# A change to a kernel

A Trainium2 kernel in raw Bass. Each change is traced through the code before it is run; then its result is given, and at the end why.

## The kernel

This version passes the check below. Parts that the changes do not touch are left out, as marked.

~~~python
from contextlib import ExitStack
import numpy as np
import concourse.bass as bass
from concourse import mybir
ALU = mybir.AluOpType
ACT = mybir.ActivationFunctionType
AX = mybir.AxisListType
F32 = mybir.dt.float32
BF16 = mybir.dt.bfloat16
F16 = mybir.dt.float16
F32R = mybir.dt.float32r
U8 = mybir.dt.uint8
U32 = mybir.dt.uint32
P = 128
NB = 16
D = 256
DC = D // P
H = 16
HD = D // H
HC = H // DC
GB = 4
NG = NB // GB
GT = GB * P
# ... lines 24 to 26 left out
        self.eng, self.sem, self.n, self.base = eng, sem, 0, None
    def sig(self, ins):
        self.n += 1
        ins.then_inc(self.sem, 1)
        return ins
    def wait(self):
        self.eng.wait_ge(self.sem, self.n if self.base is None else self.base + self.n)
    def do(self, ins):
        self.sig(ins)
        self.wait()
    def enter(self, var, per, start=0):
        self.before, self.per, self.n = self.n, per, 0
        self.base = var * per + (self.before - start * per)
    def leave(self, times):
        assert self.n == self.per, (self.n, self.per)
        self.n, self.base = self.before + times * self.per, None
def past(eng, sem, value):
    if not (isinstance(value, int) and value <= 0):
        eng.wait_ge(sem, value)
# ... lines 46 to 48 left out
    def sb(self, name, shape, dt=F32):
        return self.ctx.enter_context(self.nc.sbuf_tensor(f"{self.tag}_{name}", shape, dt))
    def ps(self, name, shape, dt=F32):
        return self.ctx.enter_context(self.nc.psum_tensor(f"{self.tag}_{name}", shape, dt))
    def sem(self, name):
        self.sems.append(self.nc.alloc_semaphore(name=f"{self.tag}_{name}"))
        return self.sems[-1]
# ... lines 56 to 64 left out
def all_row_stats(nc, dve, step, G, st6, batches=range(NB), rows=None):
    rows = G.x if rows is None else rows
    for b in batches:
        ins = nc.vector.bn_stats(out=st6[:, b * 6:(b + 1) * 6], in_=rows[:, b * D:(b + 1) * D])
    step.do(ins)
    for b in batches:
        ins = nc.vector.bn_aggr(out=G.mv[:, b * 2:b * 2 + 2], in_=st6[:, b * 6:(b + 1) * 6])
    step.do(ins)
class Loads(Region):
# ... lines 74 to 76 left out
        for name, shape, dt, src in parts:
# ... lines 78 to 80 left out
    def count(self):
        return 16 * len(self.loads)
# ... lines 83 to 95 left out
    G.ready[tag] = L
    G.ahead = G.ahead + L.loads
# ... lines 98 to 101 left out
        held, G.held = G.held[::-1], []
# ... lines 103 to 107 left out
def early_inverse(nc, G, dve, head_ready, inverse_ready):
    dve.wait_ge(head_ready, 1)
    nc.vector.reciprocal(G.rstd[:, 0:HEAD], G.std[:, 0:HEAD]).then_inc(inverse_ready, 1)
def late_roots(nc, G, std_ready):
    nc.scalar.activation(G.std[:, HEAD:], variances(G)[:, HEAD:], ACT.Sqrt, bias=G.neg1e5[:, 0:1]).then_inc(std_ready, 1)
def late_inverse(nc, G, dve, step, std_ready):
    dve.wait_ge(std_ready, 1)
    step.do(nc.vector.reciprocal(G.rstd[:, HEAD:], G.std[:, HEAD:]))
def means(G):
    return G.mv[:, :].rearrange("p (b k) -> p k b", k=2)[:, 0, :]
def variances(G):
# ... lines 119 to 125 stand in the diff
    def _(sp):
        for g in range(NG):
            sp.dma_start(G.x[:, g * GB * D:(g + 1) * GB * D].rearrange("p (b d) -> p b d", b=GB),
                         A["x"][g * GB:(g + 1) * GB].rearrange("b p d -> p b d")).then_inc(s_load[g], 16)
# ... lines 130 to 143 stand in the diff
        step.sig(nc.gpsimd.memset(G.neg_upper[:, :], 0.0))
        step.sig(nc.gpsimd.memset(G.neg1e5[:, :], LN_EPS))
        step.do(nc.gpsimd.memset(G.ones_row[:, :], 1.0))
        step.sig(nc.gpsimd.affine_select(out=G.ident[:, :], in_=G.ident[:, :], compare_op=ALU.not_equal, fill=1.0,
                                         base=0, pattern=[[-1, P]], channel_multiplier=1))
        step.sig(nc.gpsimd.affine_select(out=G.triu[:, :], in_=G.triu[:, :], compare_op=ALU.is_ge, fill=0.0,
                                         base=0, pattern=[[1, P]], channel_multiplier=-1))
        step.sig(nc.gpsimd.affine_select(out=G.neg_upper[:, :], in_=G.neg_upper[:, :], compare_op=ALU.is_ge,
                                         fill=-1e30, base=0, pattern=[[-1, P]], channel_multiplier=1))
        step.do(nc.gpsimd.affine_select(out=G.headmask[:, :], in_=G.headmask[:, :], compare_op=ALU.is_ge, fill=0.0,
                                        base=0, pattern=[[-HD, HC]], channel_multiplier=1))
        step.do(nc.gpsimd.affine_select(out=G.headmask[:, :], in_=G.headmask[:, :], compare_op=ALU.is_ge, fill=0.0,
                                        base=HD - 1, pattern=[[HD, HC]], channel_multiplier=-1))
# ... lines 157 to 159 left out
        step = Step(dve, s_step)
# ... lines 161 to 165 left out
    R = Region(nc, "finish")
# ... lines 167 to 178 left out
def transposed_attention(nc, G, A, tag, kind, w, cross=False, out_bias=False):
# ... lines 180 to 187 left out
    G.ahead = []
    R = Region(nc, tag)
    rstd, std = G.rstd, G.std
# ... lines 191 to 195 left out
    xn, xnT = ([R.sb(f"{n}{i}", [P, D]) for i in range(2)] for n in ("xn", "xnT"))
    qk, bd = ([R.sb(f"{n}{i}", [P, 2 * D]) for i in range(2)] for n in ("qk", "bd"))
    V = [R.sb(f"V{i}", [P, 2 * D]) for i in range(4)]
# ... lines 199 to 210 left out
    xn_ready, xt_done, xnT_ready, qk_done, qk_taken, qk_ready, bd_ready = (R.sem(n) for n in (
# ... lines 212 to 216 left out
    s_step, p_step = R.sem("dve_step"), R.sem("pool_step")
# ... lines 218 to 224 left out
        for dst, src, sem in loads:
# ... lines 226 to 230 left out
        step = Step(pool, p_step)
# ... lines 232 to 268 left out
    def _(pe):
# ... lines 270 to 277 left out
        def source(b, c):
# ... lines 279 to 308 left out
        def weigh_values(b):
# ... lines 310 to 316 left out
            for part in range(2):
                for c in range(DC):
                    for e in range(2):
                        for r in range(4):
                            h = 8 * c + 2 * r + e
                            pos = heads(c, r) + e
                            PT = PTa[b % 2] if r < 2 else PTb[b % 2]
# ... lines 324 to 348 left out
    def _(act):
# ... lines 350 to 390 left out
        def square(b, half):
            act.wait_ge((pa_raw, pb_raw)[half], b + 1)
            PT = (PTa, PTb)[half][b % 2][:, :]
# ... lines 394 to 419 left out
        step = Step(dve, s_step)
# ... lines 421 to 498 left out
def softmax_attention(nc, G, A, tag, kind, w, normed="layer", cross=False, biased=False, out_bias=False, saved=None, ahead=()):
# ... lines 500 to 504 left out
    G.ahead = []
# ... lines 506 to 508 left out
        G.ahead = []
    R = Region(nc, tag)
    st6 = R.sb("st6", [P, 6 * NB])
    mask2 = R.sb("mask2", [P, 2])
    xn, xnT, oT = ([R.sb(f"{n}{i}", [P, D]) for i in range(2)] for n in ("xn", "xnT", "oT"))
    qk, bd = ([R.sb(f"{n}{i}", [P, 2 * D]) for i in range(2)] for n in ("qk", "bd"))
    NV = 5
    V = [R.sb(f"V{i}", [P, 2 * D]) for i in range(NV)]
# ... lines 517 to 519 left out
    rstd, std = G.rstd, G.std
# ... lines 521 to 531 left out
        hot, piece = R.sb("hot", [P, 32]), R.sb("piece", [P, 1])
    psS, psT, psXV, psQK, psOY = R.ps("psS", [P, 2048]), R.ps("psT", [P, 512]), R.ps("psXV", [P, 512]), R.ps("psQK", [P, 512]), R.ps("psOY", [P, 512])
    zeroed, masks_ready, std_ready, weights_ready = (R.sem(n) for n in ("values_zeroed", "masks_ready", "std_ready", "weights_ready"))
    saved_ready, ms_ready, root_ready, layer_ready = (R.sem(n) for n in ("saved", "mean_square_ready", "root_ready", "layer_normed"))
    xn_ready, xt_done, xnT_ready, qk_done, q_ready, qk_ready, bd_ready = (R.sem(n) for n in (
        "xn_ready", "xT_done", "xnT_ready", "qk_done", "q_ready", "qk_ready", "bd_ready"))
# ... lines 538 to 540 left out
    s_step, p_step = R.sem("dve_step"), R.sem("pool_step")
# ... lines 542 to 547 left out
        for dst, src, sem in loads:
# ... lines 549 to 552 left out
        step = Step(pool, p_step)
# ... lines 554 to 761 left out
        step = Step(dve, s_step)
# ... lines 763 to 909 left out
def normalised_transpose(nc, G, tag, xT, router=None, logits=None, router_bias=None, loads=(), loaded=None):
    T, NPAIR, NBUF = NB * P, NB // 2, 4
    R = Region(nc, tag)
    rstd = G.rstd
    s_step = R.sem("dve_step")
    xn = [R.sb(f"xn{i}", [P, 2 * D]) for i in range(NBUF)]
    psX = [R.ps(f"psX{i}", [P, 512]) for i in range(NBUF)]
    std_ready = R.sem("std_ready")
    xn_ready, xt_done, xT_ready = R.sem("xn_ready"), R.sem("xT_done"), R.sem("xT_ready")
# ... lines 919 to 936 left out
        step = Step(dve, s_step)
# ... lines 938 to 987 left out
MAXREL = 16
# ... lines 989 to 991 left out
KEY_UNITS = [(s, j) for s in range(3) for j in range(IN3 // P)]
VALUE_TILES = [(s, r0, min(P, NB * SEG[s] - r0)) for s in range(3) for r0 in range(0, NB * SEG[s], P)]
E, F = 8, 512
FC = F // P
WE = 2 * DC * F + FC * D
NT = (2 * NB * P - E) // P + E
def experts(nc, G, A, tag, softmax_router, shared, keys=False, values=()):
    NS = NB if shared else 0
    n_experts = E + (1 if shared else 0)
# ... lines 1001 to 1009 stand in the diff
    rb = R.sb("rb", [P, E]) if tag + "_rbias" in A else None
# ... lines 1011 to 1027 stand in the diff
    work = R.sb("work", [P, 4 * F])
    sg, h = ([work[:, (2 * k + i) * F:(2 * k + i + 1) * F] for i in range(2)] for k in range(2))
    hT = [R.sb(f"hT{i}", [P, F]) for i in range(2)]
    psG, psU, psH, psY = (R.ps(n, [P, 512]) for n in ("psG", "psU", "psH", "psY"))
# ... lines 1032 to 1040 stand in the diff
        "gate_done", "silu_ready", "up_done", "h_ready", "hT_done", "hT_ready", "y_done", "y_ready", "x_ready"))
    y_stored = [R.sem(f"Y{i}_stored") for i in range(NY)]
    fetched = [R.sem(f"results{g}_fetched") for g in range(NG)]
    s_step = R.sem("dve_step")
    if keys:
        wk = [R.sb(f"wk{s}", [P, DC * IN3]) for s in range(3)]
        HU, EARLY = len(KEY_UNITS) // 2, 2 * (NG - 1)
        halves = [(rows_in_out[:, 0:GB * IN3 // 2], work[:, :])[n % 2] if n < EARLY else W[:, (n - EARLY) * GB * IN3 // 2:(n - EARLY + 1) * GB * IN3 // 2]
                  for n in range(2 * NG)]
        units = [(n, s, j) for n in range(2 * NG) for s, j in KEY_UNITS if j // (IN3 // P // 2) == n % 2]
        kw_loaded, kk_done, kk_taken = R.sem("key_weights_loaded"), R.sem("keys_done"), R.sem("keys_taken")
        kk_stored = [R.sem(f"keys{i}_stored") for i in range(2)]
    if values:
        ck = W[:, GB * IN3:2 * GB * IN3] if keys else xn[:, 0:NB * D]
        wv = {g: W[:, 2 * GB * IN3:2 * GB * IN3 + DC * IN3] if keys else xT[:, g * DC * IN3:(g + 1) * DC * IN3] for g in values}
        Vs = [W[:, (3 * keys * GB + i) * IN3:(3 * keys * GB + i + 1) * IN3] for i in range(2)]
        value_tiles = [t for t in VALUE_TILES if t[0] in values]
        vw_loaded, vv_done, vv_taken = (R.sem(n) for n in ("value_weights_loaded", "values_done", "values_taken"))
        vv_stored = [R.sem(f"values{i}_stored") for i in range(2)]
# ... lines 1060 to 1065 stand in the diff
        if rb is not None:
            sp.dma_start(rb[:, :], A[tag + "_rbias"]).then_inc(r_loaded, 16)
        if keys:
            for s, n in enumerate(("", "_ip", "_ap")):
                sp.dma_start(wk[s][:, :], A["l3x_Wk" + n]).then_inc(kw_loaded, 16)
        if shared:
            sp.dma_start(W[:, E * WE:(E + 1) * WE], A[tag + "_w"][E]).then_inc(shared_loaded, 16)
        for e in range(E):
# ... lines 1074 to 1105 stand in the diff
                load_values()
            for n in range(EARLY, 2 * NG):
                store_keys(n)
            for i in range(2):
                sp.wait_ge(kk_stored[i], 16 * NG)
# ... lines 1111 to 1116 left out
        sp.wait_ge(r_loaded, NR)
# ... lines 1118 to 1123 stand in the diff
            sp.wait_ge(fetched[g], 32)
    @block.gpsimd
    def _(pool):
        for e in range(E):
            nc.gpsimd.memset(order[:, e:e + 1], float(E - e)).then_inc(const_ready, 1)
        nc.gpsimd.memset(onesf[:, :], 1.0).then_inc(const_ready, 1)
# ... lines 1130 to 1155 stand in the diff
            for i in range(2):
                r0 = 1 + i * TK + g * GT
                o = (2 * g + i) * GB * D
                nc.gpsimd.dma_start(results[:, o:o + GB * D].rearrange("p (b d) -> p b d", d=D),
                                    G.YT[r0:r0 + GT, :].rearrange("(b p) d -> p b d", p=P)).then_inc(fetched[g], 16)
    @block.tensor
    def _(pe):
# ... lines 1163 to 1165 left out
        def transpose_x(b):
            pe.wait_ge(xn_ready, b + 1)
# ... lines 1168 to 1174 stand in the diff
                pe.wait_ge(r_loaded, NR)
            pe.wait_ge(xT_ready, b + 1)
            for c in range(DC):
                ins = nc.tensor.matmul(psR[:, b * E:(b + 1) * E], xT_of(b, c), rw[:, c * E:(c + 1) * E], start=(c == 0), stop=(c == DC - 1))
# ... lines 1179 to 1184 left out
        def count():
            pe.wait_ge(chosen, 1)
# ... lines 1187 to 1192 stand in the diff
                pe.wait_ge(XT_ready, k - 1)
            for c in range(DC):
                ins = nc.tensor.transpose(psX[k % 2][:, c * P:(c + 1) * P], X[k % NX][:, c * P:(c + 1) * P], G.ident[:, :])
            ins.then_inc(xt2_done, 1)
# ... lines 1197 to 1239 left out
        def key_unit(n):
            half, s, j = units[n]
            g = half // 2
            past(pe, kk_taken, n - 3)
            for c in range(DC):
                o = (c * NB + g * GB) * P
                ins = nc.tensor.matmul((psG, psU, psH, psY)[n % 4][:, 0:GB * SEG[s]], wk[s][:, c * IN3 + j * P:c * IN3 + (j + 1) * P],
                                       G.ctxT[:, o:o + GT].rearrange("p (b k) -> p b k", b=GB)[:, :, SEG0[s]:SEG0[s] + SEG[s]],
                                       start=(c == 0), stop=(c == DC - 1))
# ... lines 1249 to 1259 stand in the diff
            if n == max(NS - 2, 0):
                for k in range(min(2, NT)):
                    if n + k >= NS:
# ... lines 1263 to 1267 left out
            if n >= 1:
# ... lines 1269 to 1274 stand in the diff
                down(n - 1)
        def banks_free():
            pe.wait_ge(sg_ready, NALL)
            pe.wait_ge(h_ready, NALL)
            pe.wait_ge(hT_ready, NALL)
            pe.wait_ge(XT_ready, NT)
            pe.wait_ge(y_ready, NT)
# ... lines 1282 to 1298 left out
    def _(act):
        late_roots(nc, G, std_ready)
        for b in range(NB):
            act.wait_ge(xt_done, b + 1)
# ... lines 1303 to 1308 stand in the diff
            act.wait_ge(g_done, n + 1)
# ... lines 1310 to 1317 left out
        def take_rows(k):
            act.wait_ge(xt2_done, k + 1)
            if k >= 2:
                act.wait_ge(u_done, NS + k - 1)
            nc.scalar.activation(XT[k % 2][:, :], psX[k % 2][:, 0:D], ACT.Copy).then_inc(XT_ready, 1)
        def take_keys(n):
            half, s, j = units[n]
            if n % HU == 0 and half >= 2:
                act.wait_ge(kk_stored[half % 2], 16 * (half // 2))
            act.wait_ge(kk_done, n + 1)
            nc.scalar.activation(halves[half].rearrange("p (b j k) -> p j b k", b=GB, k=P)[:, j % (IN3 // P // 2), :, SEG0[s]:SEG0[s] + SEG[s]],
                                 (psG, psU, psH, psY)[n % 4][:, 0:GB * SEG[s]].rearrange("p (b k) -> p b k", b=GB), ACT.Copy).then_inc(kk_taken, 1)
# ... lines 1330 to 1335 stand in the diff
        if keys:
            act.wait_ge(kk_stored[1], 16 * EARLY // 2)
        for n in range(NALL + 1):
# ... lines 1339 to 1357 left out
    def _(dve):
        step = Step(dve, s_step)
        wide3 = [P, NB, E]
        def by_token(t):
            return t[:, :].rearrange("p (b e) -> p b e", e=E)
        def by_expert(t):
            return t[:, :].rearrange("p (e b) -> p e b", e=E)
        def wide(t):
            return t[:, :].unsqueeze(2).to_broadcast(wide3)
        for b in range(NB):
            if b == HEAD // 2:
# ... lines 1369 to 1383 stand in the diff
        if rb is not None:
            step.do(nc.vector.tensor_tensor(p3, logits, rb[:, :].unsqueeze(1).to_broadcast(wide3), ALU.add))
            logits = p3
        if softmax_router:
            step.do(nc.vector.tensor_reduce(m1[:, :], logits, AX.X, ALU.max))
            nc.vector.tensor_tensor(p3, logits, wide(m1), ALU.subtract).then_inc(shifted, 1)
        else:
            nc.vector.memset(G.pad[:, 4:5], 0.0).then_inc(shifted, 1)
# ... lines 1392 to 1401 left out
        best(by_token(t2), m2, oh2)
        nc.vector.tensor_tensor(hot[:, :], oh1[:, :], oh2[:, :], ALU.add).then_inc(chosen, 1)
        step.do(nc.vector.tensor_tensor(key[:, :], m1[:, :], m2[:, :], ALU.add))
# ... lines 1405 to 1442 stand in the diff
            if n >= 2:
                dve.wait_ge(ht_done, n - 1)
            nc.vector.tensor_tensor(h[n % 2], sg[n % 2], psU[:, :], ALU.mult).then_inc(h_ready, 1)
        def take_y(n):
            dve.wait_ge(y_done, n + 1)
            if n < NS:
                xb = G.x[:, n * D:(n + 1) * D]
                nc.vector.tensor_tensor(xb, xb, psY[:, 0:D], ALU.add).then_inc(x_ready, 1)
            else:
                k = n - NS
# ... lines 1453 to 1468 stand in the diff
            elif n == 0:
                product(0)
# ... lines 1471 to 1484 left out
        step.do(nc.vector.bn_stats(out=st6[:, b * 6:(b + 1) * 6], in_=G.x[:, b * D:(b + 1) * D]))
# ... lines 1486 to 1495 left out
def selective_scan(nc, G, A, saved):
# ... lines 1497 to 1501 left out
    loaded, NL = L.loaded, L.count()
# ... lines 1503 to 1509 stand in the diff
    xn, hT, zg, u = ([R.sb(f"{n}{i}", [P, size]) for i in range(2)] for n, size in (
        ("xn", 2 * D), ("hT", 2 * D), ("zg", 2 * P), ("u", ST * P)))
# ... lines 1512 to 1516 left out
    psX, psZ, psY0, psY1 = (R.ps(n, [P, 512]) for n in ("psX", "psZ", "psY0", "psY1"))
# ... lines 1518 to 1520 left out
    zeroed, aexp_ready, am_ready, ms_ready, root_ready, rrms_ready = (R.sem(n) for n in (
        "zeroed", "aexp_ready", "am_ready", "mean_square_ready", "root_ready", "rrms_ready"))
    xn_ready, xT_done, hT_ready, z_done, z_ready, gate_exp, dt_done, v_ready, abs_ready, exp_ready, log_ready = (R.sem(n) for n in (
        "xn_ready", "xT_done", "hT_ready", "z_done", "z_ready", "gate_exp", "dt_done", "v_ready", "abs_ready", "exp_ready", "log_ready"))
    b_done, u_ready, c_done, scanned, weighted, sum_done, yT_ready, y_done, x_ready = (R.sem(n) for n in (
# ... lines 1526 to 1529 left out
    s_step, p_step = R.sem("dve_step"), R.sem("pool_step")
# ... lines 1531 to 1534 left out
        return half(t, h).rearrange("p (s t) -> p s t", s=HS)
    @block.sync
# ... lines 1537 to 1543 stand in the diff
        step = Step(pool, p_step)
        nc.gpsimd.memset(ab[:, :], 0.0).then_inc(zeroed, 1)
        nc.gpsimd.memset(ones[:, :], 1.0).then_inc(zeroed, 1)
        pool.wait_ge(zeroed, 2)
# ... lines 1548 to 1679 left out
        step = Step(dve, s_step)
# ... lines 1681 to 1758 left out
    R = Region(nc, "l1a")
# ... lines 1760 to 1763 left out
def wide_attention(nc, G, A):
    W = 64
# ... lines 1766 to 1769 left out
    R = Region(nc, "l2a")
# ... lines 1771 to 1774 left out
    xn = [R.sb(f"xn{i}", [P, 2 * D]) for i in range(2)]
    xh, xl = ([R.sb(f"{n}{i}", [P, DC * T2], F32R) for i in range(2)] for n in ("x_high", "x_low"))
    qk = [R.sb(f"qk{i}", [P, IC * 2 * T2]) for i in range(2)]
    V = [R.sb(f"V{i}", [P, IN]) for i in range(2)]
# ... lines 1779 to 1781 left out
    rstd, std, st6 = G.rstd, G.std, R.sb("st6", [P, 6 * NB])
# ... lines 1783 to 1785 left out
    xn_ready, xt_done, xh_ready, xl_ready, c_done, c_even, c_odd = (R.sem(n) for n in (
        "xn_ready", "xT_done", "x_high_ready", "x_low_ready", "qk_done", "qk_even_taken", "qk_odd_taken"))
    s_done, shifted, e_ready, rden_ready, p_ready, pt_done, pt0_ready, pt1_ready = (R.sem(n) for n in (
# ... lines 1789 to 1792 left out
    s_step = R.sem("dve_step")
# ... lines 1794 to 2001 left out
        step = Step(dve, s_step)
# ... lines 2003 to 2094 left out
MAGIC = 1.5 * 2.0 ** 23
# ... lines 2096 to 2103 left out
    R = Region(nc, "l2xf")
    ctx = R.sb("ctx", [P, NB * D])
    w1, w2, b2 = R.sb("w1", [P, DC * F]), R.sb("w2", [P, FC * D]), R.sb("b2", [P, D])
# ... lines 2107 to 2110 left out
    xn, xT, Pn, PT = ring("xn", 2, 2 * D), ring("xT", 2, DC * T2), ring("Pn", 2, T2), ring("PT", 2, T2)
# ... lines 2112 to 2115 left out
    rstd, om, ostd = G.rstd, R.sb("om", [P, 2 * NB]), R.sb("ostd", [P, NB])
# ... lines 2117 to 2124 left out
    xn_ready, xt_done, xT_ready, s_done, max_ready, p_ready, pt_done, pt_ready, ctx_added, o_done, m_ready = (R.sem(n) for n in (
        "xn_ready", "xT_done", "xT_ready", "scores_done", "max_ready", "p_ready", "pT_done", "pT_ready", "context_added", "o_done",
        "memory_read"))
# ... lines 2128 to 2131 left out
    s_step = R.sem("dve_step")
# ... lines 2133 to 2135 left out
    FIRST = {4 * q - 12 if q > 1 else q - 8: q for q in range(NQ)}
# ... lines 2137 to 2153 left out
        for dst, src, sem in G.ahead:
# ... lines 2155 to 2332 left out
        step = Step(dve, s_step)
# ... lines 2334 to 2458 left out
    R = Region(nc, "l3a")
    R.w, R.bias3, R.bias_v = R.sb("w", [P, DC * 5 * D]), R.sb("bias3", [3, 3 * D]), R.sb("bias_v", [P, 2 * D])
    R.wo, R.bo, R.g, R.bt = R.sb("wo", [P, DC * D]), R.sb("bo", [P, D]), R.sb("ln_g", [P, DC]), R.sb("ln_b", [P, DC])
    R.loaded = R.sem("weights_loaded")
    R.loads = [(t[:, :], A["l3a_" + n], R.loaded) for t, n in (
        (R.w, "w"), (R.bias3, "bias3"), (R.bias_v, "bias_v"), (R.wo, "Wo"), (R.bo, "bo"), (R.g, "g"), (R.bt, "b"))]
    R.part = [R.sb(f"part{i}", [3, 3 * D]) for i in range(3)]
    R.partb, R.b3, R.diag = R.sb("partb", [3, 3 * D], BF16), R.sb("b3", [3, 3 * D], BF16), R.sb("diag", [P, P])
    G.l3a, G.ahead = R, R.loads
def add_identity(nc, G, dve, step, i):
    R = G.l3a
# ... lines 2470 to 2475 left out
    R = G.l3a
# ... lines 2477 to 2480 left out
    R = G.l3a
# ... lines 2482 to 2493 left out
    R = G.l3a
# ... lines 2495 to 2498 left out
    xn, xnT, Fq, V, sq, fn = ring("xn", 3, D), ring("xnT", 2, D), ring("F", 4, 3 * D), ring("V", 5, 2 * D), ring("sq", 2, 3 * D), ring("fn", 2, 3 * D)
    qT, s1, OUT, on, oT = ring("qT", 2, D), ring("s1", 2, D), ring("out", 4, D), ring("on", 2, D), ring("oT", 2, D)
    s0, diag, b3 = B.sb("s0", [P, D]), R.diag, R.b3
    ss = B.sb("ss", [P, NB * NH3])
    rstd, om, ostd = G.rstd, B.sb("om", [P, 2 * NB]), B.sb("ostd", [P, NB])
# ... lines 2504 to 2508 left out
    xn_ready, xt_done, xnT_ready, q_done, k_done, v_done, q_taken, k_taken, v_ready = (B.sem(n) for n in (
        "xn_ready", "xT_done", "xnT_ready", "q_done", "k_done", "v_done", "q_taken", "k_taken", "v_ready"))
# ... lines 2511 to 2514 left out
    s_step = B.sem("dve_step")
# ... lines 2516 to 2666 left out
        step = Step(dve, s_step)
# ... lines 2668 to 2761 left out
    R = Region(nc, "l3f_w")
    R.w1q, R.wext, R.wtop, R.sw, R.isw = R.sb("w1q", [P, 2048], BF16), R.sb("wext", [P, 4]), R.sb("wtop", [P, 4]), R.sb("sw", [P, 2]), R.sb("isw", [P, 2])
    R.w = [G.ctxT[:, i * 2048:(i + 1) * 2048] for i in range(2)]
    R.w2q = G.ctxT[:, 0:1024].bitcast(BF16)
    R.loaded, R.wext_ready, R.wtop_ready, R.sw_ready, R.step = (R.sem(n) for n in (
        "w1_loaded", "ranges_ready", "tops_ready", "scales_ready", "pool_step"))
# ... lines 2768 to 2809 left out
    def count(table, n):
        sem = table[n % FC]
        return sem, sum(table[m % FC] is sem for m in range(n + 1))
# ... lines 2813 to 3060 left out
def stream_attention(nc, G, A):
# ... lines 3062 to 3083 left out
    K, V = [R.sb(f"K{i}", [P, IN]) for i in range(2)], [R.sb(f"V{i}", [P, IN]) for i in range(2)]
# ... lines 3085 to 3087 left out
    PT = [R.sb(f"PT{i}", [P, HH * P]) for i in range(2)]
# ... lines 3089 to 3340 left out
    def _(pool):
# ... lines 3342 to 3353 left out
        step.do(nc.gpsimd.affine_select(out=inside[:, :], in_=inside[:, :], compare_op=ALU.is_ge, fill=0.0,
                                        base=S0 - 2 + MAXREL, pattern=[[-1, BAND]], channel_multiplier=-1))
# ... lines 3356 to 3402 left out
    def _(dve):
# ... lines 3404 to 3427 left out
        def subtract(n):
# ... lines 3429 to 3572 left out
def row(a):
# ... lines 3574 to 3601 left out
def program(nc, A):
    G = Shared()
    with ExitStack() as ctx:
        def sb(name, shape, dt=F32):
            return ctx.enter_context(nc.sbuf_tensor(name, shape, dt))
# ... lines 3607 to 3613 left out
        G.neg1e5 = sb("ln_eps", [P, 1])
        G.halves = sb("halves", [P, 1])
# ... lines 3616 to 3625 stand in the diff
        G.CD = nc.dram_tensor("cumulative_rows", (2, 64 + RROWS * (H // 2) * P), F32, kind="Internal").ap()
        G.context_loaded = nc.alloc_semaphore(name="context_loaded")
        G.ready, G.held, G.ahead = {}, [], []
# ... lines 3629 to 3647 left out
~~~

## The check

Each version is built for the chip and then run in the instruction-level simulator with its race detector on. The run must end, and the outputs must be finite and agree with the reference within bounds. A version can fail by a data race, a semaphore race, a deadlock, NaN or inf, wrong values, a read of memory that it has not written, or a refusal by the build. The simulator fills memory that was never written with NaN and refuses most reads of bytes that still belong to an earlier tile.

## Change 1, to the kernel above

~~~diff
--- before.py
+++ after.py
@@ -119,7 +119,7 @@
     return G.mv[:, :].rearrange("p (b k) -> p k b", k=2)[:, 1, :]
 def setup(nc, G, A):
     R = Region(nc, "setup")
-    s_load, s_step, s_pool, s_zero = [R.sem(f"x{g}_loaded") for g in range(NG)], R.sem("dve_step"), R.sem("pool_step"), R.sem("zeros_ready")
+    s_load, s_step, s_pool = [R.sem(f"x{g}_loaded") for g in range(NG)], R.sem("dve_step"), R.sem("pool_step")
     st6 = R.sb("st6", [P, 6 * NB])
     block = R.block()
     @block.sync
@@ -130,14 +130,12 @@
         for dst, src, sem in G.ahead:
             sp.dma_start(dst, src).then_inc(sem, 16)
         sp.dma_start(G.ctxT[:, :], A["ctxT"]).then_inc(G.context_loaded, 16)
-        sp.wait_ge(s_zero, 1)
-        sp.dma_start(G.XS.rearrange("(t p) d -> p t d", p=P), G.zeros[:, :].unsqueeze(1).to_broadcast([P, NT, D + 1])).then_inc(G.xs_zeroed, 16)
         if not G.ahead:
             sp.wait_ge(G.context_loaded, 16)
     @block.gpsimd
     def _(pool):
         step = Step(pool, s_pool)
-        nc.gpsimd.memset(G.zeros[:, :], 0.0).then_inc(s_zero, 1)
+        step.sig(nc.gpsimd.memset(G.zeros[:, :], 0.0))
         step.sig(nc.gpsimd.memset(G.ident[:, :], 0.0))
         step.sig(nc.gpsimd.memset(G.triu[:, :], 1.0))
         step.sig(nc.gpsimd.memset(G.headmask[:, :], 1.0))
@@ -1001,9 +999,7 @@
     TK = NB * P
     R = Region(nc, tag)
     W = R.sb("W", [P, n_experts * WE])
-    D1 = D + 1
-    xn = R.sb("xn", [P, NB * D1])
-    ids = xn[:, :].rearrange("p (b d) -> p b d", d=D1)[:, :, D]
+    xn = R.sb("xn", [P, NB * D])
     NXT = NB if shared else 2
     xT = R.sb("xT", [P, NXT * D])
     rw = R.sb("rw", [P, DC * E])
@@ -1011,17 +1007,23 @@
     rstd = G.rstd
     prob, t1, t2, oh1, oh2, hot, slot, first, counts = (R.sb(n, [P, NB * E]) for n in (
         "prob", "t1", "t2", "oh1", "oh2", "hot", "slot", "first", "counts"))
-    m1, m2, key, w1, w2, s1, s2 = (R.sb(n, [P, NB]) for n in ("m1", "m2", "key", "w1", "w2", "s1", "s2"))
-    row1, row2 = R.sb("row1", [P, NB], U32), R.sb("row2", [P, NB], U32)
+    m1, m2, key, w1, w2 = (R.sb(n, [P, NB]) for n in ("m1", "m2", "key", "w1", "w2"))
+    NC = 2 * NB
+    slots, tile_at = R.sb("slots", [P, NC]), R.sb("tile_at", [P, NC])
+    tile_of, place_of, choice_no = (R.sb(n, [P, NC], BF16) for n in ("tile_of", "place_of", "choice_no"))
+    place_no, tile_no = R.sb("place_no", [P, P], BF16), R.sb("tile_no", [P, NT], BF16)
+    row_no, held, entry, source = R.sb("row_no", [P, 1]), R.sb("held", [P, NT]), R.sb("entry", [P, NT]), R.sb("source", [P, NT], U32)
     order, tiles, ends, base = (R.sb(n, [P, E]) for n in ("order", "tiles", "ends", "base"))
     cum, full, past_end = R.sb("cum", [P, 64]), R.sb("full", [P, E * NB]), R.sb("past_end", [P, NT * (E - 1)])
     which, offset = R.sb("which", [P, NT]), R.sb("offset", [P, NT], mybir.dt.int32)
     onesf = R.sb("ones", [P, P])
     st6 = R.sb("st6", [P, 6 * NB])
     NX, NY = 4, 4
-    rows_in_out = R.sb("rows_in_out", [P, NX * D1 + NY * D])
-    X = [rows_in_out[:, i * D1:(i + 1) * D1] for i in range(NX)]
-    Y = [rows_in_out[:, NX * D1 + i * D:NX * D1 + (i + 1) * D] for i in range(NY)]
+    rows_in_out = R.sb("rows_in_out", [P, (NX + NY) * D])
+    X = [rows_in_out[:, i * D:(i + 1) * D] for i in range(NX)]
+    Y = [rows_in_out[:, (NX + i) * D:(NX + i + 1) * D] for i in range(NY)]
+    scratch = xn[:, :].bitcast(BF16)
+    places, marks, in_tile = scratch[:, 0:NC * P], scratch[:, NC * P:NC * (P + 2 * NT)], scratch[:, NC * (P + 2 * NT):NC * (P + 3 * NT)]
     dest, spare, below = R.sb("dest", [P, NT], U32), R.sb("spare", [P, NT]), R.sb("below", [P, 1])
     results = W[:, 2 * NB * D * (2 if keys else 1):2 * NB * D * (3 if keys else 2)]
     XT = [R.sb(f"XT{i}", [P, D]) for i in range(2)]
@@ -1032,9 +1034,9 @@
     psX, psR, psC = [R.ps(f"psX{i}", [P, 512]) for i in range(2)], R.ps("psR", [P, 512]), R.ps("psC", [P, 512])
     r_loaded, w_loaded, shared_loaded = R.sem("router_loaded"), R.sem("weights_loaded"), R.sem("shared_weights_loaded")
     std_ready, xn_ready, xt_done, xT_ready, r_done = (R.sem(n) for n in ("std_ready", "xn_ready", "xT_done", "xT_ready", "router_done"))
-    const_ready, shifted, e_ready, chosen, c_done, rows_ready, offset_ready = (R.sem(n) for n in (
-        "constants_ready", "logits_shifted", "prob_ready", "chosen", "counts_done", "rows_ready", "offsets_ready"))
-    scattered, ids_ready, second_ids, dest_ready = [R.sem(f"rows_scattered{i}") for i in range(2)], R.sem("ids_ready"), R.sem("second_ids_ready"), R.sem("destinations_ready")
+    const_ready, shifted, e_ready, chosen, c_done, offset_ready = (R.sem(n) for n in (
+        "constants_ready", "logits_shifted", "prob_ready", "chosen", "counts_done", "offsets_ready"))
+    rows_stored, marked, table_done, indices_ready = (R.sem(n) for n in ("rows_stored", "slots_marked", "slot_table_done", "indices_ready"))
     x_loaded = [R.sem(f"X{i}_loaded") for i in range(NX)]
     xt2_done, XT_ready = R.sem("XT_done"), R.sem("XT_ready")
     g_done, sg_ready, u_done, h_ready, ht_done, hT_ready, y_done, y_ready, x_ready = (R.sem(n) for n in (
@@ -1060,6 +1062,8 @@
     block = R.block()
     NR = 16 * (2 if rb is not None else 1)
     NALL = NS + NT
+    def key_half(n):
+        return G.KD[n // 2].rearrange("p (b h m) -> p b h m", b=GB, h=2)[:, :, n % 2, :]
     @block.sync
     def _(sp):
         sp.dma_start(rw[:, :], A[tag + "_router"]).then_inc(r_loaded, 16)
@@ -1074,32 +1078,17 @@
             sp.dma_start(W[:, e * WE:(e + 1) * WE], A[tag + "_w"][e]).then_inc(w_loaded, 16)
         def store_keys(n):
             sp.wait_ge(kk_taken, (n + 1) * HU)
-            half = G.KD[n // 2].rearrange("p (b h m) -> p b h m", b=GB, h=2)[:, :, n % 2, :]
+            half = key_half(n)
             sp.dma_start(half, halves[n].rearrange("p (b m) -> p b m", b=GB)).then_inc(kk_stored[n % 2], 16)
         def load_values():
             sp.dma_start(ck[:, :], A["ctx_packed"]).then_inc(vw_loaded, 16)
             for g in values:
                 sp.dma_start(wv[g], A["l3x_Wv" + ("", "_ip", "_ap")[g]]).then_inc(vw_loaded, 16)
-        if keys:
-            for n in range(EARLY):
-                store_keys(n)
-        for i in range(2):
-            sp.wait_ge(scattered[i], 16 * NB)
-        if keys:
-            sp.wait_ge(kk_stored[0], 16 * EARLY // 2)
-        def load(k):
-            if k >= NX:
-                sp.wait_ge(xt2_done, k - NX + 1)
-                sp.wait_ge(dest_ready, k - NX + 1)
-            sp.dma_start(X[k % NX][:, :], G.XS[k * P:(k + 1) * P, :]).then_inc(x_loaded[k % NX], 16)
-        for k in range(NX):
-            load(k)
         if values and not keys:
             sp.wait_ge(xt_done, NB)
+            sp.wait_ge(rows_stored, 16 * NG)
             sp.wait_ge(u_done, NS)
             load_values()
-        for k in range(NX, NT):
-            load(k)
         if keys:
             if values:
                 sp.wait_ge(y_ready, NT)
@@ -1118,6 +1107,7 @@
         sp.wait_ge(w_loaded, 16 * E)
         if shared:
             sp.wait_ge(shared_loaded, 16)
+        sp.wait_ge(rows_stored, 16 * NG)
         for i in range(NX):
             sp.wait_ge(x_loaded[i], 16 * len(range(i, NT, NX)))
         for g in range(NG):
@@ -1130,26 +1120,24 @@
         nc.gpsimd.memset(first[:, :], 1.0).then_inc(const_ready, 1)
         pool.wait_ge(const_ready, E + 2)
         nc.gpsimd.memset(first[:, :].rearrange("p (e b) -> p e b", e=E)[:, :, 0:1], 0.0).then_inc(const_ready, 1)
-        pool.wait_ge(G.xs_zeroed, 16 * G.zeroed)
-        pool.wait_ge(rows_ready, 1)
-        pool.wait_ge(ids_ready, 1)
-        def scatter(row, half):
-            for b in range(half * NB // 2, (half + 1) * NB // 2):
-                nc.gpsimd.indirect_dma_start(G.XS[:, :], bass.IndirectOffsetOnAxis(row[:, b:b + 1], 0), xn[:, b * D1:(b + 1) * D1], None)\
-                    .then_inc(scattered[half], 16)
-        scatter(row1, 0)
-        scatter(row1, 1)
-        for half in range(2):
-            pool.wait_ge(scattered[half], 16 * NB // 2)
-            own = ids[:, half * NB // 2:(half + 1) * NB // 2]
-            nc.gpsimd.tensor_scalar(own, own, float(TK), 1.0, ALU.add, ALU.mult).then_inc(second_ids, 1)
-            pool.wait_ge(second_ids, half + 1)
-            scatter(row2, half)
+        for k in range(NC):
+            nc.gpsimd.memset(choice_no[:, k:k + 1], float(k)).then_inc(const_ready, 1)
+        pool.wait_ge(rows_stored, 16 * NG)
+        pool.wait_ge(indices_ready, 1)
+        def gather(k):
+            past(pool, xt2_done, k - NX + 1)
+            if keys and k == 0:
+                pool.wait_ge(kk_stored[0], 16 * EARLY // 2)
+            nc.gpsimd.indirect_dma_start(X[k % NX][:, :], None, G.XN[:, :], bass.IndirectOffsetOnAxis(source[:, k:k + 1], 0))\
+                .then_inc(x_loaded[k % NX], 16)
+        for k in range(NX):
+            gather(k)
         for k in range(NT):
             pool.wait_ge(y_ready, k + 1)
-            pool.wait_ge(dest_ready, k + 1)
             nc.gpsimd.indirect_dma_start(G.YT[:, :], bass.IndirectOffsetOnAxis(dest[:, k:k + 1], 0), Y[k % NY][:, :], None)\
                 .then_inc(y_stored[k % NY], 16)
+            if k + NX < NT:
+                gather(k + NX)
         for i in range(NY):
             pool.wait_ge(y_stored[i], 16 * len(range(i, NT, NY)))
         for g in range(NG):
@@ -1168,7 +1156,7 @@
             if b >= 2:
                 pe.wait_ge(xT_ready, b - 1)
             for c in range(DC):
-                ins = nc.tensor.transpose(psX[b % 2][:, c * P:(c + 1) * P], xn[:, b * D1 + c * P:b * D1 + (c + 1) * P], G.ident[:, :])
+                ins = nc.tensor.transpose(psX[b % 2][:, c * P:(c + 1) * P], xn[:, b * D + c * P:b * D + (c + 1) * P], G.ident[:, :])
             ins.then_inc(xt_done, 1)
         def route(b):
             if b == 0:
@@ -1187,6 +1175,13 @@
             pe.wait_ge(const_ready, E + 3)
             nc.tensor.matmul(psC[:, 0:NB * E], G.triu[:, :], hot[:, :], start=True, stop=True)
             nc.tensor.matmul(psC[:, NB * E:2 * NB * E], onesf[:, :], hot[:, :], start=True, stop=True).then_inc(c_done, 1)
+        def slot_table():
+            for k in range(NC):
+                if k % (NC // 2) == 0:
+                    pe.wait_ge(marked, 1 + k // (NC // 2))
+                ins = nc.tensor.matmul(psC[:, 0:2 * NT], places[:, k * P:(k + 1) * P], marks[:, k * 2 * NT:(k + 1) * 2 * NT],
+                                       start=(k == 0), stop=(k == NC - 1))
+            ins.then_inc(table_done, 1)
         def transpose_rows(k):
             pe.wait_ge(x_loaded[k % NX], 16 * (k // NX + 1))
             if k >= 2:
@@ -1249,11 +1244,13 @@
             ins.then_inc(kk_done, 1)
         if keys:
             pe.wait_ge(kw_loaded, 16 * 3)
-            for n in range(8):
+            for n in range(10):
                 key_unit(n)
-        count()
-        if keys:
-            for n in range(8, EARLY * HU):
+            count()
+            for n in range(10, 40):
+                key_unit(n)
+            slot_table()
+            for n in range(40, EARLY * HU):
                 key_unit(n)
             pe.wait_ge(kk_taken, EARLY * HU)
         for n in range(NALL + 1):
@@ -1269,6 +1266,10 @@
                 transpose_h(n - 1)
             if n < NALL:
                 up(n)
+            if shared and n == 0:
+                count()
+            if shared and n == 3:
+                slot_table()
             if NS <= n + 2 < NALL:
                 transpose_rows(n + 2 - NS)
             if n >= 1:
@@ -1303,6 +1304,11 @@
             if b >= NXT:
                 act.wait_ge(r_done, b - NXT + 1)
             nc.scalar.activation(xT[:, (b % NXT) * D:(b % NXT + 1) * D], psX[b % 2][:, 0:D], ACT.Copy).then_inc(xT_ready, 1)
+            if b % GB == GB - 1:
+                act.wait_ge(xn_ready, b + 1)
+                g = b // GB
+                nc.scalar.dma_start(G.XN[g * GT:(g + 1) * GT, :].rearrange("(b p) d -> p b d", p=P),
+                                    xn[:, g * GB * D:(g + 1) * GB * D].rearrange("p (b d) -> p b d", d=D)).then_inc(rows_stored, 16)
         act.wait_ge(shifted, 1)
         nc.scalar.activation(prob[:, :], prob[:, :], ACT.Exp if softmax_router else ACT.Sigmoid).then_inc(e_ready, 1)
         def silu(n):
@@ -1330,6 +1336,10 @@
         if keys:
             for n in range(EARLY * HU):
                 take_keys(n)
+                if n % HU == HU - 1:
+                    half = n // HU
+                    act.wait_ge(kk_taken, n + 1)
+                    nc.scalar.dma_start(key_half(half), halves[half].rearrange("p (b m) -> p b m", b=GB)).then_inc(kk_stored[half % 2], 16)
         if not shared:
             take_rows(0)
             take_rows(1)
@@ -1369,15 +1379,15 @@
                 late_inverse(nc, G, dve, step, std_ready)
                 step.do(nc.vector.memset(cum[:, :], 1.0))
                 step.do(nc.vector.tensor_tensor_scan(which[:, :], cum[:, 0:NT], cum[:, 0:NT], -1.0, ALU.mult, ALU.add))
-            nc.vector.tensor_scalar(xn[:, b * D1:b * D1 + D], G.x[:, b * D:(b + 1) * D], G.mv[:, 2 * b:2 * b + 1], rstd[:, b:b + 1],
+            nc.vector.tensor_scalar(xn[:, b * D:(b + 1) * D], G.x[:, b * D:(b + 1) * D], G.mv[:, 2 * b:2 * b + 1], rstd[:, b:b + 1],
                                     ALU.subtract, ALU.mult).then_inc(xn_ready, 1)
         step.sig(nc.vector.tensor_reduce(below[:, :], G.triu[:, :], AX.X, ALU.add))
-        step.do(nc.vector.tensor_scalar(key[:, :], which[:, 0:NB], float(P), float(P + 1), ALU.mult, ALU.add))
+        step.do(nc.vector.tensor_scalar(row_no[:, :], below[:, :], -1.0, float(P + 1), ALU.mult, ALU.add))
         step.do(nc.vector.tensor_scalar(spare[:, :], which[:, :], float(P), float(2 * TK + P + 1), ALU.mult, ALU.add))
         step.do(nc.vector.tensor_scalar(spare[:, :], spare[:, :], below[:, 0:1], None, ALU.subtract))
-        nc.vector.tensor_scalar(ids, key[:, :], below[:, 0:1], None, ALU.subtract).then_inc(ids_ready, 1)
-        dve.wait_ge(ids_ready, 1)
-        dve.wait_ge(const_ready, E + 3)
+        step.sig(nc.vector.tensor_copy(tile_no[:, :], which[:, :]))
+        dve.wait_ge(const_ready, E + 3 + NC)
+        step.do(nc.vector.tensor_tensor_scan(place_no[:, :], onesf[:, :], onesf[:, :], -1.0, ALU.mult, ALU.add))
         dve.wait_ge(r_done, NB)
         logits = psR[:, 0:NB * E].rearrange("p (b e) -> p b e", e=E)
         p3 = by_token(prob)
@@ -1405,38 +1415,6 @@
         step.do(nc.vector.reciprocal(key[:, :], key[:, :]))
         step.sig(nc.vector.tensor_tensor(w1[:, :], m1[:, :], key[:, :], ALU.mult))
         step.sig(nc.vector.tensor_tensor(w2[:, :], m2[:, :], key[:, :], ALU.mult))
-        dve.wait_ge(c_done, 1)
-        dve.wait_ge(chosen, 1)
-        within = psC[:, 0:NB * E].rearrange("p (b e) -> p e b", e=E)
-        total = psC[:, NB * E:2 * NB * E].rearrange("p (b e) -> p e b", e=E)
-        hot3 = hot[:, :].rearrange("p (b e) -> p e b", e=E)
-        step.sig(nc.vector.tensor_copy(by_expert(t1), total))
-        step.do(nc.vector.tensor_tensor(by_expert(slot), within, hot3, ALU.subtract))
-        step.do(nc.vector.tensor_tensor_scan(counts[:, :], first[:, :], t1[:, :], 0.0, ALU.mult, ALU.add))
-        step.sig(nc.vector.tensor_tensor(slot[:, :], slot[:, :], t1[:, :], ALU.subtract))
-        step.do(nc.vector.tensor_scalar(key[:, :], which[:, 0:NB], float(P), None, ALU.mult))
-        step.do(nc.vector.tensor_tensor(by_expert(full), by_expert(counts)[:, :, NB - 1:NB].to_broadcast([P, E, NB]),
-                                        key[:, :].unsqueeze(1).to_broadcast([P, E, NB]), ALU.is_gt))
-        step.sig(nc.vector.tensor_tensor(slot[:, :], slot[:, :], counts[:, :], ALU.add))
-        step.do(nc.vector.tensor_reduce(tiles[:, :], by_expert(full), AX.X, ALU.add))
-        step.do(nc.vector.tensor_tensor_scan(ends[:, :], cum[:, 0:E], tiles[:, :], 0.0, ALU.mult, ALU.add))
-        step.do(nc.vector.tensor_tensor(base[:, :], ends[:, :], tiles[:, :], ALU.subtract))
-        step.do(nc.vector.tensor_scalar(base[:, :], base[:, :], float(P), None, ALU.mult))
-        step.do(nc.vector.tensor_tensor(by_expert(slot), by_expert(slot), base[:, :].unsqueeze(2).to_broadcast([P, E, NB]), ALU.add))
-        slot3 = slot[:, :].rearrange("p (e b) -> p b e", e=E)
-        step.sig(nc.vector.tensor_tensor(by_token(t1), by_token(oh1), slot3, ALU.mult))
-        step.do(nc.vector.tensor_tensor(by_token(t2), by_token(oh2), slot3, ALU.mult))
-        step.sig(nc.vector.tensor_reduce(s1[:, :], by_token(t1), AX.X, ALU.add))
-        step.do(nc.vector.tensor_reduce(s2[:, :], by_token(t2), AX.X, ALU.add))
-        step.sig(nc.vector.tensor_copy(row1[:, :], s1[:, :]))
-        step.do(nc.vector.tensor_copy(row2[:, :], s2[:, :]))
-        nc.vector.memset(G.pad[:, 5:6], 0.0).then_inc(rows_ready, 1)
-        past3 = past_end[:, :].rearrange("p (t e) -> p t e", e=E - 1)
-        step.do(nc.vector.tensor_tensor(past3, which[:, :].unsqueeze(2).to_broadcast([P, NT, E - 1]),
-                                        ends[:, 0:E - 1].unsqueeze(1).to_broadcast([P, NT, E - 1]), ALU.is_ge))
-        step.do(nc.vector.tensor_reduce(which[:, :], past3, AX.X, ALU.add))
-        step.do(nc.vector.tensor_scalar(which[:, :], which[:, :], float(WE), None, ALU.mult))
-        nc.vector.tensor_copy(offset[:, :], which[:, :]).then_inc(offset_ready, 1)
         def product(n):
             dve.wait_ge(sg_ready, n + 1)
             dve.wait_ge(u_done, n + 1)
@@ -1453,16 +1431,87 @@
                 if k >= NY:
                     dve.wait_ge(y_stored[k % NY], 16 * (k // NY))
                 nc.vector.tensor_copy(Y[k % NY][:, :], psY[:, 0:D]).then_inc(y_ready, 1)
-        def destinations(k):
-            dve.wait_ge(x_loaded[k % NX], 16 * (k // NX + 1))
-            own = X[k % NX][:, D:D1]
-            step.do(nc.vector.tensor_scalar(spare[:, k:k + 1], own, 0.0, spare[:, k:k + 1], ALU.is_equal, ALU.mult))
-            nc.vector.tensor_tensor(dest[:, k:k + 1], spare[:, k:k + 1], own, ALU.add).then_inc(dest_ready, 1)
-        for k in range(max(0, 2 - NS)):
-            destinations(k)
-        for n in range(NALL + 1):
-            if NS <= n + 2 < NALL:
-                destinations(n + 2 - NS)
+        def find_slots():
+            dve.wait_ge(c_done, 1)
+            dve.wait_ge(chosen, 1)
+            within = psC[:, 0:NB * E].rearrange("p (b e) -> p e b", e=E)
+            total = psC[:, NB * E:2 * NB * E].rearrange("p (b e) -> p e b", e=E)
+            hot3 = hot[:, :].rearrange("p (b e) -> p e b", e=E)
+            step.sig(nc.vector.tensor_copy(by_expert(t1), total))
+            step.do(nc.vector.tensor_tensor(by_expert(slot), within, hot3, ALU.subtract))
+            step.do(nc.vector.tensor_tensor_scan(counts[:, :], first[:, :], t1[:, :], 0.0, ALU.mult, ALU.add))
+            step.sig(nc.vector.tensor_tensor(slot[:, :], slot[:, :], t1[:, :], ALU.subtract))
+            step.do(nc.vector.tensor_scalar(key[:, :], which[:, 0:NB], float(P), None, ALU.mult))
+            step.do(nc.vector.tensor_tensor(by_expert(full), by_expert(counts)[:, :, NB - 1:NB].to_broadcast([P, E, NB]),
+                                            key[:, :].unsqueeze(1).to_broadcast([P, E, NB]), ALU.is_gt))
+            step.sig(nc.vector.tensor_tensor(slot[:, :], slot[:, :], counts[:, :], ALU.add))
+            step.do(nc.vector.tensor_reduce(tiles[:, :], by_expert(full), AX.X, ALU.add))
+            step.do(nc.vector.tensor_tensor_scan(ends[:, :], cum[:, 0:E], tiles[:, :], 0.0, ALU.mult, ALU.add))
+            step.do(nc.vector.tensor_tensor(base[:, :], ends[:, :], tiles[:, :], ALU.subtract))
+            step.do(nc.vector.tensor_scalar(base[:, :], base[:, :], float(P), None, ALU.mult))
+            step.do(nc.vector.tensor_tensor(by_expert(slot), by_expert(slot), base[:, :].unsqueeze(2).to_broadcast([P, E, NB]), ALU.add))
+            slot3 = slot[:, :].rearrange("p (e b) -> p b e", e=E)
+            step.sig(nc.vector.tensor_tensor(by_token(t1), by_token(oh1), slot3, ALU.mult))
+            step.do(nc.vector.tensor_tensor(by_token(t2), by_token(oh2), slot3, ALU.mult))
+            step.sig(nc.vector.tensor_reduce(slots[:, 0:NB], by_token(t1), AX.X, ALU.add))
+            step.do(nc.vector.tensor_reduce(slots[:, NB:], by_token(t2), AX.X, ALU.add))
+            step.do(nc.vector.tensor_scalar(tile_at[:, :], slots[:, :], 1.0 / P, 0.5 / P - 0.5, ALU.mult, ALU.add))
+            step.do(nc.vector.tensor_scalar(tile_at[:, :], tile_at[:, :], MAGIC, None, ALU.add))
+            step.do(nc.vector.tensor_scalar(tile_of[:, :], tile_at[:, :], -MAGIC, None, ALU.add))
+            step.do(nc.vector.scalar_tensor_tensor(place_of[:, :], tile_of[:, :], -float(P), slots[:, :], ALU.mult, ALU.add))
+        def mark_tiles():
+            shape = [P, NC, NT]
+            own = in_tile[:, :].rearrange("p (k t) -> p k t", t=NT)
+            two = marks[:, :].rearrange("p (k i t) -> p i k t", i=2, t=NT)
+            dve.wait_ge(rows_stored, 16 * NG)
+            dve.wait_ge(xt_done, NB)
+            step.do(nc.vector.tensor_tensor(own, tile_no[:, :].unsqueeze(1).to_broadcast(shape), tile_of[:, :].unsqueeze(2).to_broadcast(shape),
+                                            ALU.is_equal))
+            step.sig(nc.vector.tensor_scalar(two[:, 0], own, row_no[:, 0:1], None, ALU.mult))
+            step.sig(nc.vector.tensor_tensor(two[:, 1], own, choice_no[:, :].unsqueeze(2).to_broadcast(shape), ALU.mult))
+        def mark_places(half):
+            ks = slice(half * NC // 2, (half + 1) * NC // 2)
+            shape = [P, NC // 2, P]
+            step.do(nc.vector.tensor_tensor(places[:, half * NC * P // 2:(half + 1) * NC * P // 2].rearrange("p (k i) -> p k i", i=P),
+                                            place_no[:, :].unsqueeze(1).to_broadcast(shape),
+                                            place_of[:, ks].unsqueeze(2).to_broadcast(shape), ALU.is_equal))
+            nc.vector.memset(G.pad[:, 5:6], 0.0).then_inc(marked, 1)
+        def find_rows():
+            dve.wait_ge(table_done, 1)
+            step.do(nc.vector.tensor_copy(held[:, :], psC[:, 0:NT]))
+            step.do(nc.vector.scalar_tensor_tensor(entry[:, :], psC[:, NT:2 * NT], float(P), held[:, :], ALU.mult, ALU.add))
+            step.sig(nc.vector.scalar_tensor_tensor(spare[:, :], entry[:, :], 0.0, spare[:, :], ALU.is_equal, ALU.mult))
+            step.do(nc.vector.tensor_scalar(held[:, :], entry[:, :], TK + 0.5, -float(TK), ALU.is_gt, ALU.mult))
+            step.do(nc.vector.tensor_tensor(held[:, :], held[:, :], entry[:, :], ALU.add))
+            step.sig(nc.vector.tensor_tensor(dest[:, :], spare[:, :], entry[:, :], ALU.add))
+            step.do(nc.vector.tensor_scalar(source[:, :], held[:, :], -1.0, 0.0, ALU.add, ALU.max))
+            nc.vector.memset(G.pad[:, 6:7], 0.0).then_inc(indices_ready, 1)
+        def find_offsets():
+            past3 = past_end[:, :].rearrange("p (t e) -> p t e", e=E - 1)
+            step.do(nc.vector.tensor_tensor(past3, which[:, :].unsqueeze(2).to_broadcast([P, NT, E - 1]),
+                                            ends[:, 0:E - 1].unsqueeze(1).to_broadcast([P, NT, E - 1]), ALU.is_ge))
+            step.do(nc.vector.tensor_reduce(which[:, :], past3, AX.X, ALU.add))
+            step.do(nc.vector.tensor_scalar(which[:, :], which[:, :], float(WE), None, ALU.mult))
+            nc.vector.tensor_copy(offset[:, :], which[:, :]).then_inc(offset_ready, 1)
+        if shared:
+            product(0)
+        find_slots()
+        if shared:
+            product(1)
+            take_y(0)
+        mark_tiles()
+        mark_places(0)
+        if shared:
+            product(2)
+            take_y(1)
+        mark_places(1)
+        if shared:
+            product(3)
+            take_y(2)
+        find_rows()
+        find_offsets()
+        FIRST = 4 if shared else 0
+        for n in range(FIRST, NALL + 1):
             if n >= 1 and n < NALL:
                 product(n)
                 take_y(n - 1)
@@ -1503,7 +1552,6 @@
     if G.next == "l1x":
         load_early(nc, G, "l1x", attention_loads(nc, G, A, "l1x"))
     loads, G.ahead = G.ahead, []
-    G.zeroed += 1
     R = Region(nc, "scan")
     Am = R.sb("Am", [P, ST])
     ms, rt, eps = R.sb("ms", [P, NB]), R.sb("rt", [P, NB]), R.sb("eps", [P, 1])
@@ -1537,7 +1585,6 @@
     def _(sp):
         for dst, src, sem in loads:
             sp.dma_start(dst, src).then_inc(sem, 16)
-        sp.dma_start(G.XS.rearrange("(t p) d -> p t d", p=P), G.zeros[:, :].unsqueeze(1).to_broadcast([P, NT, D + 1])).then_inc(G.xs_zeroed, 16)
         sp.wait_ge(loaded, NL)
     @block.gpsimd
     def _(pool):
@@ -3616,10 +3663,9 @@
         G.pad = sb("pad", [1, 16])
         G.xmax, G.xmin, G.ranged, G.finished = sb("token_max", [P, NB]), sb("token_min", [P, NB]), 0, False
         G.ones_row = sb("ones_row", [1, P])
-        G.zeros, G.zeroed = sb("zeros", [P, D + 1]), 1
-        G.XS = nc.dram_tensor("rows_by_expert", (NT * P, D + 1), F32, kind="Internal").ap()
+        G.zeros = sb("zeros", [P, P])
+        G.XN = nc.dram_tensor("rows_by_token", (NB * P, D), F32, kind="Internal").ap()
         G.YT = nc.dram_tensor("results_by_token", (1 + 2 * NB * P + NT * P, D), F32, kind="Internal").ap()
-        G.xs_zeroed = nc.alloc_semaphore(name="xs_zeroed")
         G.KD = nc.dram_tensor("keys", (4, P, 4 * H * 64), F32, kind="Internal").ap()
         G.VD = nc.dram_tensor("values", (NB * P, H * 64), F32, kind="Internal").ap()
         G.RD = nc.dram_tensor("relative_rows", (2, RROWS * (H // 2) * (RROWS + SEG[0] - 1)), F32, kind="Internal").ap()
~~~

### Trace

1. Hunks, in order:
   - setup loses `s_zero`, the XS zeroing DMA and its wait; the zeros memset becomes `step.sig`.
   - In experts, `xn` pitch goes from D+1 to D. `ids`, `row1/row2` and `s1/s2` go; `slots`, `tile_at`, bf16 tables, `row_no`, `held`, `entry`, `source` and an `xn` bitcast `scratch` come.
   - Semaphores `rows_ready`, `scattered`, `ids_ready`, `second_ids`, `dest_ready` are replaced by `rows_stored`, `marked`, `table_done`, `indices_ready`.
   - SP loses the early key stores and the X loads.
   - Pool gains `choice_no` memsets and gathers from `G.XN`.
   - PE gains `slot_table` into `psC`, and `count()` moves.
   - ACT gains DMAs for `xn` rows and key halves.
   - The DVE set-up lines change, and routing is split into functions interleaved with shared products.
   - scan loses its zeroing; `G.XS` becomes `G.XN`.

2. Setup. Does any wait still name `xs_zeroed` or `s_zero`? The pool wait `pool.wait_ge(G.xs_zeroed, ...)` goes with its producers, and `G.zeroed += 1` goes too. The memset of zeros is still counted through `step.sig` before the later `step.do`. Other users of the narrower `G.zeros` are in left-out lines.

3. Scratch size. NT = (4096-8)//128 + 8 = 39 and NC = 32. `xn` holds 4096 fp32, so 8192 bf16. places take 4096, marks 32*78 = 2496, in_tile 32*39 = 1248: 7840, which fits. `rows_in_out` is 8*256 = 2048 floats, and `halves` takes GB*IN3/2 of it; with IN3 = 16*64 = 1024 (H*64, as in the KD shape) that is 2048. It fits exactly.

4. Who still reads `xn` when the marks overwrite it? The transposes and the row stores do. `mark_tiles` waits `rows_stored, 16 * NG` (four DMAs, full 64) and `xt_done, NB`. That covers both. Later `load_values` overwrites `xn` after `u_done, NS`; up(15) follows `slot_table` (n == 3) on PE, where matmuls complete in order. Covered.

5. PE and DVE order with shared, NS = 16. PE n=0: up(0), count. DVE: product(0), find_slots (c_done), product(1) (up(1) at n=1), take_y(0) (down(0) at n=1), mark_tiles, mark_places(0), product(2), take_y(1) (down(1) at n=2), mark_places(1). PE n=3: up(3), then slot_table waits marked 1 and 2, then down(2). DVE product(3) needs up(3), take_y(2) needs down(2). The loop resumes at FIRST = 4 with product(4), take_y(3). No cycle.

6. Without shared, is `count()` still reached? Only under `if keys:`. The removed zeroings number two (setup and scan), which suggests two experts calls; the calls themselves are left out. With keys, units 10 to 39 run between count and slot_table, and these units wait on ACT's `kk_taken`, not on the DVE, so no cycle shows.

7. Pool gathers. gather(0..3) skip the `past` wait. Row k+4 follows `y_ready, k + 1`, which implies row k was transposed. PE needs row n+2 at iteration n, gathered after y(n-2), produced in iteration n-1. It proceeds. The first gather over `rows_in_out` waits `kk_stored[0]` at 48, covering halves 0, 2, 4.

8. `const_ready`: E for order, 1 for onesf, 1 for first, 1 for the partial first, then NC. The DVE waits E+3+NC, equal to the total.

9. Arithmetic. `triu` row p has 128-p ones, so below = 128-p and row_no = 129-below = p+1. Entry = 128*choice + p + 1, at most 4096. Row, choice, tile and place values stay under 256, exact in bf16. `tile_at` for slot 127 is 0.496, rounding to 0; for slot 128 it is 0.504, rounding to 1. An empty slot gives entry 0, source 0, destination a spare row. The values come out right, provided `row_no` reads a finished `below`.

10. So is `below` finished at that read? The DVE lines are:
`step.sig(nc.vector.tensor_reduce(below[:, :], G.triu[:, :], AX.X, ALU.add))`
`step.do(nc.vector.tensor_scalar(row_no[:, :], below[:, :], -1.0, float(P + 1), ALU.mult, ALU.add))`
`sig` only does `self.n += 1` and `ins.then_inc(self.sem, 1)`. `do` is `self.sig(ins)` followed by `self.wait()`, so its wait stands after its own instruction. Suppose n is m before: the reduce takes s_step to m+1, row_no issues at once, and the wait for m+2 follows row_no. Nothing on the DVE stands between writer and reader.

11. Before the change the line in that place read `which[:, 0:NB]`, and its `do` waited for both, so the first read of `below` (the second `spare` line) came after a wait. The replaced line moved the first read ahead of that wait. Can engine order save it? The Trainium skill's Vector engine page says the drain between DVE instructions does not make a same-engine read-after-write safe, and that a `[P,1]` result of a reduce read by the very next instruction without a semaphore was measured stale (as a scalar operand). Its hold rule does not help on what is printed either: row_no reads SBUF from a [P,1] tile and starts in the same quadrant as the reduce. No line closes this.

12. The new `sig` lines. In `mark_tiles`, two[:, 0] and two[:, 1] both read `own`, written under a `do`; `mark_places` then waits for all. In `find_rows`, `spare` is signalled, the next line reads only `entry`, and `dest` comes after two waits; `dest` itself is waited by the `source` line before `indices_ready`. `tile_no` copies `which` and is read much later. The two memsets of `G.pad[:, 5:6]` have a full step between them. These are ordered.

13. New operands: matmul with both operands bf16 into fp32 `psC` columns 0:78 is one bank; `scalar_tensor_tensor` takes one PSUM input. `place_no` is a scan with a bf16 output holding 0 to 127; whether the builder objects is not shown. Old `psC` reads finish under steps before `marked`.

14. Forecast: the unordered write and read of `below` occurs in every experts call, on every schedule, early in the DVE stream and before any gather. A data race reported on `below` is expected first. A builder refusal of the bf16 scan, or a call with neither keys nor shared, remains only a slight alternative.

Verdict before the run: it fails with a data race (chance of passing: 6 in 100).

### Result

The version failed with a data race.

~~~text
RaceCondition: Single-core race (core 0)
READ(l0f_below) without proper synchronization with prior op WRITE(l0f_below) which is DVE instruction #469, but this READ is only synchronized with DVE instructions through #458.
Prior Instruction I-9444 : DVE TensorReduce out=[dt.float32@l0f_below_set:[[1, 128], [1, 1]]] in=[dt.float32@triu_set:[[128, 128], [1, 128]]] op=AluOpType.add axis=AxisListType.X  update:S[l0f_dve_step]++1
Current Instruction I-9445 : DVE TensorScalarPtr out=[dt.float32@l0f_row_no_set:[[1, 128], [1, 1]]] in=[dt.float32@l0f_below_set:[[1, 128], [1, 1]], -1, 129] op0=AluOpType.mult reverse0=False op1=AluOpType.add reverse1=False apply_transpose=False is_tensor_scalar_addr=False is_scalar_tensor_tensor=False is_tensor_tensor_scan=False negate_second_output=False  update:S[l0f_dve_step]++1
~~~

## Trying a fix

Steps 10 and 11 found this fault: I-9444 is the `tensor_reduce` that writes `below`, DVE instruction #469, and I-9445 the `row_no` line, synchronized only through #458. A wait is owed between them; making the reduce's `step.sig` a `step.do` supplies it and leaves the new line intact.

~~~diff
--- before.py
+++ after.py
@@ -1382,5 +1382,5 @@
             nc.vector.tensor_scalar(xn[:, b * D:(b + 1) * D], G.x[:, b * D:(b + 1) * D], G.mv[:, 2 * b:2 * b + 1], rstd[:, b:b + 1],
                                     ALU.subtract, ALU.mult).then_inc(xn_ready, 1)
-        step.sig(nc.vector.tensor_reduce(below[:, :], G.triu[:, :], AX.X, ALU.add))
+        step.do(nc.vector.tensor_reduce(below[:, :], G.triu[:, :], AX.X, ALU.add))
         step.do(nc.vector.tensor_scalar(row_no[:, :], below[:, :], -1.0, float(P + 1), ALU.mult, ALU.add))
         step.do(nc.vector.tensor_scalar(spare[:, :], which[:, :], float(P), float(2 * TK + P + 1), ALU.mult, ALU.add))
~~~

`step.do` waits for the reduce's own count before `row_no` issues, and both forms add one to `s_step`, so no later count moves. Nothing that the reduce needs comes from a later DVE line, so no deadlock follows. The remaining risk is a second fault that the early stop hid: the bf16 scan, the interleaving of routing with the shared products, the gathers or the rows stored from the ACT queue. Steps 3 to 9 and 12 found none there. Chance of passing: 80 in 100.

The patched version passed the check.

The run confirms that a wait between the reduce and the `row_no` line cures the fault; it is simulated, not run on a chip. The patch adds one wait and leaves the rest of the change as it is. By the code, moving the `row_no` line below the first `spare` line, whose `do` waits for the reduce, would also serve; that was not run. Steps 3 to 9 and 12 did not examine whether the build takes the bf16 scan, so their finding no fault says nothing of it; step 13 had left it open.

## Why change 1 failed

The rule comes from the code of `Step`: `sig` only counts an instruction, and the wait in `do` stands after its own instruction, so a `do` protects the lines after it and not its own read. Before the change the next line wrote `key` from `which`, and its wait also covered the reduce.

A chip would likely be harmed too (not run). The Trainium skill's Vector engine page says that the drain does not make a same-engine read-after-write safe. It measured a `[P,1]` reduce result read stale as the next instruction's scalar operand; here it is the tensor input. A stale `below` would corrupt `row_no`, and through it `entry`, `source` and `dest`.

The trace in hindsight. Steps 10 and 11 decided it, and both hold.

The pass of the patched version settles for the check the doubt of step 13 about the bf16 scan into `place_no`. It also supports the orderings closed in steps 4, 5, 7 and 12, though none of them was tested alone. Step 2 on users of `G.zeros` and step 3 on `IN3 = 1024`, inferred from the `KD` shape, touch left-out lines; step 6 guesses two experts calls from the removed zeroings.

To carry over. When a change replaces or inserts a line after a signalled but unawaited instruction, check whether the new line reads that instruction's output, because a wait that follows the new line orders only what comes after it.
